# A change to a kernel

A Trainium2 kernel in raw Bass. Each change is traced through the code before it is run; then its result is given, and at the end why.

## The inputs

From the reference program:

~~~python
kernel_name = 'mk_lm_tower_d1_tok_ids768_r4_e3adf7'
~~~

The reference program's inputs, by name, type and shape:

~~~text
x: int32 [32, 128]
itok_BS_0_4999: int32 [32, 128]
mask_BS_i0_1: int32 [32, 128]
pos_BS: int32 [32, 128]
L0_tok_word_table: float32 [30522, 192]
L0_tok_domain_table: float32 [1250, 128]
L0_tok_pos_table: float32 [128, 192]
L0_tok_type_table: float32 [2, 192]
L0_tok_proj_w: float32 [192, 128]
L0_tok_proj_b: float32 [192]
L0_tok_ln_gamma: float32 [192]
L0_tok_ln_beta: float32 [192]
L0_attn_Wqr: float32 [192, 192]
L0_attn_Wqi: float32 [192, 192]
L0_attn_Wkr: float32 [192, 192]
L0_attn_Wki: float32 [192, 192]
L0_attn_Wv: float32 [192, 192]
L0_ffn_ln1_w: float32 [192]
L0_ffn_ln1_b: float32 [192]
L0_ffn_ln2_w: float32 [192]
L0_ffn_ln2_b: float32 [192]
L0_ffn_attn_qkv_w: float32 [192, 576]
L0_ffn_attn_qkv_b: float32 [576]
L0_ffn_attn_proj_w: float32 [192, 192]
L0_ffn_attn_proj_b: float32 [192]
L0_ffn_w_g: float32 [192, 8]
L0_ffn_exp_fc_w: float32 [8, 192, 768]
L0_ffn_exp_fc_b: float32 [8, 1, 768]
L0_ffn_exp_proj_w: float32 [8, 768, 192]
L0_ffn_exp_proj_b: float32 [8, 1, 192]
~~~

## The kernel

This version passes the check below. Parts that the changes do not touch are left out, as marked.

~~~python
from contextlib import ExitStack
import concourse.bass as bass
from concourse import mybir
F32 = mybir.dt.float32
F32R = mybir.dt.float32r
BF16 = mybir.dt.bfloat16
I32 = mybir.dt.int32
U32 = mybir.dt.uint32
ALU = mybir.AluOpType
ACT = mybir.ActivationFunctionType
AX = mybir.AxisListType
SEQS, SEQ, HID = 32, 128, 192
REST = HID - 128
TOKENS = SEQS * SEQ
HEADS, HEAD_DIM = 12, 16
GROUP = 4
GROUPS = SEQS // GROUP
BLOCKS = 3
JOBS = GROUP * BLOCKS
EXPERTS, TOPK, FF = 8, 2, 768
FF_CHUNKS = FF // 128
CAP = (TOPK * 5 * TOKENS) // (4 * EXPERTS)
CAP += CAP % 2
SLOTS = EXPERTS * CAP
# ... lines 25 to 27 left out
WORD_EPS, LN_EPS = 1e-12, 1e-5
STEPS = 16
RING = 3
SCORE_SLOT = {"mag": 2, "cau": 3}
EXP_SLOT = 4
MAG_PROJ = (3, 7, 12, 12, 13, 13, 14, 14, 15)
MAG_VALUE = (9, 14)
CAU_PROJ = (2, 4, 6, 8, 10, 12)
CAU_VALUE = (5, 8, 11, 14)
def back_fills(at):
    fills = [("probT", at)] if 0 <= at < JOBS else []
    return fills + [("ctx", s) for s in range(GROUP) if at == 3 * s + 5]
def magnitude_fills(at):
    fills = back_fills(at - STEPS)
    fills += [("proj", k) for k in range(9) if at == MAG_PROJ[k] - STEPS]
    fills += [("value", k) for k in range(2) if at == MAG_VALUE[k] - STEPS]
    fills += [("domT", 0), ("domT", 1)] if at == 1 - 2 * STEPS else []
# ... lines 45 to 58 stand in the diff
FIRST_PASS, LAST_PASS = -2, 2 * GROUPS + 1
PASSES = range(FIRST_PASS, LAST_PASS + 1)
def group_of(p, away):
    g = p + away
    return g if 0 <= g < 2 * GROUPS else None
def fills_of(p, slot):
    some = []
    for away in (-1, -2, 0, 1, 2):
# ... lines 67 to 73 stand in the diff
    for _slot in range(STEPS):
        for _g, _f in fills_of(_p, _slot):
            PLACE[_g, _f] = (len(PLACE) % RING, len(PLACE) // RING)
FILLS = len(PLACE)
class Phase:
    def __init__(self, sem, name, values_per_fill):
        self.values_per_fill = values_per_fill
        self.high_done = sem(f"{name}_high_done")
        self.scores_full = sem(f"{name}_scores_full")
        self.scores_free = sem(f"{name}_scores_free")
        self.max_done = sem(f"{name}_max_done")
# ... lines 85 to 90 left out
        self.step = {}
        self.sem, self.name = sem, name
    def named(self, what):
        if what not in self.step:
            self.step[what] = self.sem(f"{self.name}_{what}")
        return self.step[what]
def tower_kernel(nc, ids, kinds, word_table, domain_table, pos_table, kind_rows, domain_w, mag_qk, mag_v,
                 causal_qk, causal_qk_b, causal_v, ln_cols, rows, out_w, gate_w, fc_w, fc_b, pj_w, pj_b, out):
    ctx = ExitStack()
    with ctx:
        def sb(name, shape, dt=F32):
            return ctx.enter_context(nc.sbuf_tensor(name, shape, dt))
        def pb(name, shape):
            return ctx.enter_context(nc.psum_tensor(name, shape, F32))
        def sem(name):
            return ctx.enter_context(nc.semaphore(name))
        token_in = nc.dram_tensor("token_in", [TOKENS, 256 + TOPK], F32, kind="Internal").ap()
# ... lines 108 to 110 left out
        resid = sb("resid", [128, SEQS, HID])
        xin = sb("xin", [128, SEQS, HID])
        logits = sb("logits", [128, SEQS, EXPERTS])
# ... lines 114 to 136 left out
        id_all = sb("id_all", [128, 3, SEQS], I32)
        id_now = sb("id_now", [128, 3, GROUP], I32)
        work = sb("work", [128, 4096])
        kind_f = xin[:, :, :].rearrange("p t d -> p (t d)")[0:3, 0:TOKENS]
# ... lines 141 to 151 left out
            k_of = [early(f"k{u}", [128, BLOCKS, GROUP, 2, 128]) for u in range(2)]
        low_hot_at = sb("low_hot", [128, BLOCKS * GROUP * 128], F32R)
        high_hot_at = sb("high_hot", [128, BLOCKS * GROUP * 128], F32R)
        fc_hi = sb("fc_hi", [128, 2, 2, FF], F32R)
        fc_lo = sb("fc_lo", [128, 2, 2, FF], F32R)
        vals_of = [vals[:, :, :, :], work[:, 2560:4096].rearrange("p (s h d) -> p s h d", s=GROUP, h=HEADS)]
        stats = sb("stats", [128, GROUP, 6])
        moments = sb("moments", [128, GROUP, 2])
        rstd = sb("rstd", [128, 6, GROUP])
        o_w = sb("o_w", [128, 2, HID])
        g_w = sb("g_w", [128, 2, EXPERTS])
# ... lines 163 to 169 stand in the diff
        z_stats = sb("z_stats", [128, 6])
        z_moments = sb("z_moments", [128, 2])
        number = work[:, 3840:3968]
        below = sb("below", [128, 128], BF16)
        ones_b = sb("ones_b", [128, 128], BF16)
        one_f = sb("one_f", [128, TOPK * SEQS])
        token_no = work[:, 1472:1536]
        scratch = work[:, 0:1536].rearrange("p (a n) -> p a n", n=256)
        best = scratch[:, 0, :].rearrange("p (t e) -> p t e", e=8)
        best_at = scratch[:, 1, :].bitcast(U32).rearrange("p (t e) -> p t e", e=8)
        choice = sb("choice", [128, TOPK, SEQS])
        hot = scratch[:, 2, :].bitcast(BF16).rearrange("p (t e) -> p t e", e=EXPERTS)
        rank_e = work[:, 768:1280].rearrange("p (t e) -> p t e", e=EXPERTS)
        rank = sb("rank", [128, TOPK, SEQS])
        keep = sb("keep", [128, TOPK, SEQS])
        slot_f = work[:, 1280:1472].rearrange("p (a n) -> p a n", a=3)
# ... lines 186 to 188 left out
        PAIRS_AT_ONCE, HOT_RING = 4, 3
# ... lines 190 to 203 left out
        weight = sb("weight", [128, SEQS, TOPK])
        gap = sb("gap", [128, 3, SEQS])
        fc_bias = sb("fc_bias", [128, EXPERTS, FF_CHUNKS])
        mag = Phase(sem, "mag", 2)
        cau = Phase(sem, "cau", 1)
        phase_of = lambda n: (mag, n) if n < GROUPS else (cau, n - GROUPS)
        ring_full = [sem(f"ring_full{i}") for i in range(RING)]
        ring_free = [sem(f"ring_free{i}") for i in range(RING)]
# ... lines 212 to 298 left out
        def _(sp):
            def load(dst, src, done=const_loaded):
                sp.dma_start(dst, src).then_inc(done, 16)
# ... lines 302 to 336 left out
            sp.wait_ge(cau.pv_done, JOBS * GROUPS + 2)
# ... lines 338 to 351 left out
            for i in range(OUT_RING):
                sp.wait_ge(y_stored[i], 16 * EXPERTS * CAP_TILES // OUT_RING)
            sp.wait_ge(resid_stored, 16 * GROUPS)
        @blk.gpsimd
        def _(pool):
# ... lines 357 to 379 left out
            def power(n, src, dst, eps, p, name):
                k = p.named(name + "_eps")
                gp.tensor_scalar(dst, src, eps, None, ALU.add).then_inc(k, 1)
                pool.wait_ge(k, n + 1)
                gp.tensor_tensor(dst, dst, half[:, 0:dst.shape[1]], ALU.pow).then_inc(p.named(name), 1)
# ... lines 385 to 430 left out
            def move_rows():
                pool.wait_ge(map_ready, 1)
                slots_at_hand(0, slot_src, 0, 0, src_copied)
                pool.wait_ge(rows_stored, 2 * 16 * GROUPS)
# ... lines 435 to 438 left out
                pool.wait_ge(resid_stored, 16 * GROUPS)
# ... lines 440 to 458 left out
                with pool.Fori(1, EXPERTS // 2 - 1, 1) as r:
                    expert(r * 2, 0, True)
                    expert(r * 2 + 1, 1, True)
                expert(EXPERTS - 2, 0, True)
                expert(EXPERTS - 1, 1, False)
            def layer_norm_scales(g):
                n = g
                pool.wait_ge(cau.named("moments"), n + 1)
                power(n, moments[:, :, 1], rstd[:, 0, :], LN_EPS, cau, "first_rstd")
                k = cau.named("second_var")
                pool.wait_ge(cau.named("first_rstd"), n + 1)
                gp.tensor_tensor(rstd[:, 2, :], moments[:, :, 1], rstd[:, 0, :], ALU.mult).then_inc(k, 1)
                pool.wait_ge(k, 2 * n + 1)
                gp.tensor_tensor(rstd[:, 3, :], rstd[:, 2, :], rstd[:, 0, :], ALU.mult).then_inc(k, 1)
                pool.wait_ge(k, 2 * n + 2)
                power(n, rstd[:, 3, :], rstd[:, 1, :], LN_EPS, cau, "second_rstd")
            def z_scale(g, s):
                n = GROUP * g + s
                pool.wait_ge(cau.named("z_moments"), n + 1)
                power(n, z_moments[:, 1:2], rstd[:, 4, 0:1], LN_EPS, cau, "z_rstd")
            def keep_z(g, s):
                n = GROUP * g + s
                gp.tensor_tensor(resid[:, n, :], resid[:, n, :], xin[:, n, :], ALU.add
                                 ).then_inc(cau.named("resid_added"), 1)
                pool.wait_ge(cau.named("resid_added"), n + 1)
                pool.wait_ge(z_ready, n + 1)
                gp.tensor_copy(xin[:, n, :], z[:, s % 2, :]).then_inc(z_kept, 1)
            def one_pass(p):
                ready, before, coming, fetched = (group_of(p, away) for away in (-1, -2, 2, 3))
# ... lines 488 to 497 stand in the diff
                        layer_norm_scales(coming - GROUPS)
                    if fetched is not None and fetched < GROUPS:
                        gather_step(fetched, slot)
            for p in range(FIRST_PASS - 1, LAST_PASS + 1):
                one_pass(p)
            pool.wait_ge(cau.pv_done, JOBS * GROUPS + 2)
            gp.iota(number, pattern=[[1, 128]], base=0, channel_multiplier=0,
                    allow_small_or_imprecise_dtypes=True)
            gp.iota(token_no, pattern=[[0, TOPK], [128, SEQS]], base=1, channel_multiplier=1,
                    allow_small_or_imprecise_dtypes=True)
            gp.iota(spare_row[:, :], pattern=[[0, EXPERTS], [128, CAP_TILES]], base=TOKENS + 1, channel_multiplier=1,
# ... lines 509 to 511 left out
        def _(pe):
            for i in range(RING):
                pe.sem_inc(ring_free[i], 1)
            for p in (mag, cau):
# ... lines 516 to 518 left out
            def transpose(dst, src, n=128):
                return pe.transpose(dst, src, ident[0:n, 0:n])
            def split_product(dst, x, w_cols, v, begun=None):
                pairs = ((x[0], w_cols[0]), (x[0], w_cols[1]), (x[1], w_cols[0]), (x[2], w_cols[2]),
                         (x[2], w_cols[3]))
                for k, (a, w) in enumerate(pairs):
                    lhs, rhs = (a, w) if v else (w, a)
                    last = pe.matmul(dst, lhs, rhs, start=(k == 0), stop=(k == 4))
                    if begun is not None and k == 0:
                        last.then_inc(begun, 1)
                return last
            def taken_out(n, *fills):
                last = {}
                for f in fills:
                    i, use = PLACE[n, f]
                    last[i] = max(last.get(i, 0), use)
                for i, use in last.items():
                    pe.wait_ge(ring_free[i], use + 2)
            def fill(number, f):
                p, g = phase_of(number)
                i, n = PLACE[number, f]
                kind, s = f
                pe.wait_ge(ring_free[i], n + 1)
                dst = ps_ring[:, i, :]
                if kind == "xT":
                    pe.wait_ge(p.x_ready, GROUP * g + 2 * s + 2)
                    for t in range(2):
                        for c in range(2):
                            last = transpose(dst[:, 256 * t + 128 * c:256 * t + 128 * c + 128],
                                             xn[:, 2 * s + t, 128 * c:128 * c + 128])
                elif kind == "proj":
                    m, b = divmod(s, 3)
                    if s == 0:
                        taken_out(number, ("xT", 0), ("xT", 1))
                        if p is cau and g == 0:
                            pe.wait_ge(cau_w_split, 2)
                    col = slice(128 * b, 128 * b + 128)
                    last = split_product(dst, (x_hi[:, 0, :], x_lo[:, :], x_hi[:, 1, :]),
                                         (w_hi[:, 0, m, col], w_lo[:, 0, m, col], w_hi[:, 1, m, col],
                                          w_lo[:, 1, m, col]), False)
                elif kind == "value":
                    for t in range(p.values_per_fill):
                        k = 128 * (p.values_per_fill * s + t)
                        tok = slice(k, k + 128)
                        last = split_product(dst[:, HID * t:HID * t + HID],
                                             (x_hi[:, 0, tok], x_lo[:, tok], x_hi[:, 1, tok]),
                                             (v_hi[:, 0, :], v_lo[:, 0, :], v_hi[:, 1, :], v_lo[:, 1, :]), True)
                elif kind == "domT":
                    pe.wait_ge(dom_got, 16 * GROUP * (g + 1))
                    for t in range(2):
                        last = transpose(dst[:, 128 * t:128 * t + 128], got_dom[:, 2 * s + t, :])
                elif kind == "embed":
                    taken_out(number, ("domT", s))
                    pe.wait_ge(p.named("kinds_done"), 1)
                    for t in (2 * s, 2 * s + 1):
                        o = HID * (t % 2)
                        k = 128 * (GROUP * g + t)
                        pe.matmul(dst[:, o:o + HID], dom_t[:, t, :], dom_w[:, :], start=True, stop=False)
                        last = pe.matmul(dst[:, o:o + HID], kind_f[:, k:k + 128], kind_w[:, :],
                                         start=False, stop=True)
                elif kind == "ctxT":
                    pe.wait_ge(p.named("ctx_dup"), GROUP * g + s + 1)
                    transpose(dst[:, 0:128], ctx_n[:, 0:128])
                    last = transpose(dst[:, 128:256], ctx_n[:, 128:256])
                elif kind == "out":
                    taken_out(number, ("ctxT", s))
                    pe.matmul(dst[:, 0:HID], ctxn_t[:, 0, :], o_w[:, 0, :], start=True, stop=False)
                    last = pe.matmul(dst[:, 0:HID], ctxn_t[0:REST, 1, :], o_w[0:REST, 1, :],
                                     start=False, stop=True)
                elif kind == "zT":
                    pe.wait_ge(z_ready, GROUP * g + s + 1)
# ... lines 590 to 603 stand in the diff
                        last = transpose(dst[:, 128 * h:128 * h + 128], probs[:, s, h, :])
                elif kind == "ctx":
                    pe.wait_ge(p.ctx_copied, GROUP * g + s + 2)
                    for b in range(BLOCKS):
                        last = transpose(dst[:, 128 * b:128 * b + 128], ctx_t[:, b, :])
                last.then_inc(ring_full[i], 1)
            def scores(number, j):
                p, g = phase_of(number)
                q, k = q_of[number % 2], k_of[number % 2]
                s, b = divmod(j, 3)
                if j == 0:
                    taken_out(number, *[("proj", n) for n in range(9 if p is mag else 6)])
                for pair in range(2):
                    pe.wait_ge(p.scores_free, 2 * (JOBS * g + j) + pair + 1)
                    if p is cau and g == 0 and j == 0:
                        pe.wait_ge(mag.scores_free, 2 * JOBS * GROUPS + 2)
                    for h in (2 * pair, 2 * pair + 1):
                        r = slice(32 * h, 32 * h + 32)
                        if p is mag:
# ... lines 623 to 628 left out
            def values_product(number, j):
                p, g = phase_of(number)
                s, b = divmod(j, 3)
                i, n = PLACE[number, ("probT", j)]
                pe.wait_ge(ring_free[i], n + 2)
                if b == 0:
                    pe.wait_ge(p.ctx_copied, GROUP * g + s + 1)
                for h in range(4):
                    last = pe.matmul(ps_ctx[32 * h:32 * h + 32, 128 * b:128 * b + 128],
                                     vals_of[number % 2][:, s, 4 * b + h, :], prob_t[:, j % 2, h, :],
                                     start=True, stop=True, skip_group_check=True)
                last.then_inc(p.pv_done, 1)
            def one_pass(p):
                now, ready = group_of(p, 0), group_of(p, -1)
                for slot in range(STEPS):
                    fills = fills_of(p, slot)
                    if ready is not None and slot < JOBS:
                        fill(*fills.pop(0))
                    if now is not None and 0 <= slot - SCORE_SLOT[phase_of(now)[0].name] < JOBS:
                        scores(now, slot - SCORE_SLOT[phase_of(now)[0].name])
                    if ready is not None and 1 <= slot <= JOBS:
                        values_product(ready, slot - 1)
                    for n, f in fills:
# ... lines 652 to 663 left out
            for q in range(chunks):
                pe.wait_ge(hots_made, q + 1)
                k, at = divmod(q, chunks // TOPK)
# ... lines 667 to 678 left out
            def turn_x(e, c):
                t0, nt = CHUNKS[c]
                pe.wait_ge(x_loaded[c], e * (16 * nt) + 16 * nt)
                for m in range(t0 // 2, (t0 + nt) // 2):
                    i, n = turn_place(e, m)
                    pe.wait_ge(ex_turn_free[i], n + 1)
                    for t in (2 * m, 2 * m + 1):
                        for part in range(2):
                            at = 256 * (t % 2) + 128 * part
# ... lines 688 to 690 left out
            def first_layer(u, e, c):
# ... lines 692 to 697 left out
                tok = slice(0, 128 * nt)
                for f_ in range(FF_CHUNKS):
                    i = f_ % FC_RING
                    pe.wait_ge(gelu_done[i], e * 6 + 2 * c + f_ // FC_RING + 1)
                    col = slice(128 * f_, 128 * f_ + 128)
                    split_product(ps_scores[:, i, tok], (x_hi[:, 0, tok], x_lo[:, tok], x_hi[:, 1, tok]),
# ... lines 704 to 706 left out
            def second_layer(r, u, e, c):
# ... lines 708 to 712 left out
                for t in range(t0, t0 + nt):
                    i, n = y_place(e, t)
                    pe.wait_ge(y_free[i], n + 1)
                    tok = slice(128 * (t - t0), 128 * (t - t0) + 128)
                    for f_ in range(FF_CHUNKS):
                        last = pe.matmul(ps_y[i][:, 0:HID], hidden[:, c % 2, f_, tok], pj_w_sb[:, u, f_, :],
# ... lines 719 to 733 left out
            with pe.Fori(0, EXPERTS // 2 - 1, 1) as r:
                expert(r, 0, True)
                expert(r, 1, True)
            expert(EXPERTS // 2 - 1, 0, True)
            expert(EXPERTS // 2 - 1, 1, False)
        @blk.scalar
        def _(act):
            sc = nc.scalar
            def split_weights_high(loaded, done, m):
                act.wait_ge(loaded, 6 * 16)
                raw_qk, raw_v = raw_weights(m)
                sc.activation(w_hi[:, :, 0:m, :], raw_qk, ACT.Copy).then_inc(done, 1)
                sc.activation(v_hi[:, :, :], raw_v, ACT.Copy).then_inc(done, 1)
            def fill(number, f):
                p, g = phase_of(number)
# ... lines 749 to 755 stand in the diff
                tok = slice(128 * s, 128 * s + 128)
                if kind == "xT":
                    two = slice(256 * s, 256 * s + 256)
                    by_chunk = src.rearrange("p (s c t) -> p c s t", s=2, c=2)
                    if p is mag:
                        sc.activation(x_hi[:, :, two].rearrange("p c (s t) -> p c s t", s=2), by_chunk,
                                      ACT.Copy).then_inc(p.high_done, 1)
                    else:
                        if s > 0:
                            fi, fn = PLACE[number, ("xT", s - 1)]
                            act.wait_ge(ring_free[fi], fn + 2)
                        for c in range(2):
                            last = sc.activation(x_full[:, c, :].rearrange("p (s t) -> p s t", s=2),
                                                 by_chunk[:, c, :, :], ACT.Identity, bias=ln_c[:, 2 + c:3 + c],
                                                 scale=ln_c[:, c:c + 1])
                        last.then_inc(p.high_done, 1)
                elif kind == "proj":
                    m, b = divmod(s, 3)
                    q, k = q_of[number % 2], k_of[number % 2]
                    view = src.rearrange("p (s k) -> p s k", s=GROUP)
                    if p is mag:
                        sc.activation(q[:, b, :, :] if m == 0 else k[:, b, :, m - 1, :], view, ACT.Copy
                                      ).then_inc(ring_free[i], 1)
                    else:
                        if g >= 2:
                            act.wait_ge(cau.scores_full, 2 * JOBS * (g - 1))
                        sc.activation(q[:, b, :, :] if m == 0 else k[:, b, :, 0, :], view, ACT.Identity,
                                      bias=qk_b[:, s:s + 1]).then_inc(ring_free[i], 1)
                elif kind == "value":
                    if g >= 2:
                        act.wait_ge(mag.pv_done, JOBS * (g - 2) + 3 * (2 * s + 1) + 3 + 2)
                    sc.activation(vals_of[number % 2][:, 2 * s:2 * s + 2, :, 0:HEAD_DIM],
                                  src[:, 0:2 * HID].rearrange("p (s h d) -> p s h d", s=2, h=HEADS),
                                  ACT.Copy).then_inc(ring_free[i], 1)
                elif kind == "domT":
                    sc.activation(dom_t[:, 2 * s:2 * s + 2, :], src[:, 0:256].rearrange("p (s t) -> p s t", s=2),
                                  ACT.Copy).then_inc(ring_free[i], 1)
                elif kind == "ctxT":
                    sc.activation(ctxn_t, src[:, 0:256].rearrange("p (c t) -> p c t", c=2),
                                  ACT.Copy).then_inc(ring_free[i], 1)
                elif kind == "zT":
                    sc.activation(z_t[:, 0, tok], src[:, 0:128], ACT.Identity, bias=ln_c[:, 6:7],
# ... lines 798 to 806 stand in the diff
                                  ACT.Exp if p is mag else ACT.Copy).then_inc(ring_free[i], 1)
            def squares(g, j):
                act.wait_ge(mag.max_done, JOBS * g + j + 1)
                for pair in range(2):
                    act.wait_ge(mag.scores_full, 2 * (JOBS * g + j) + pair + 1)
                    h = slice(2 * pair, 2 * pair + 2)
                    sc.activation(square[:, j % 2, h, :, :].rearrange("p h m k -> p h (m k)"),
                                  ps_scores[:, h, 0:256], ACT.Square).then_inc(mag.scores_free, 1)
            def roots(g, s):
                act.wait_ge(mag.max_done, JOBS * g + 3 * s + 3 + 2)
                sc.activation(row_root[:, s, :], row_max[:, s, :], ACT.Sqrt, scale=1.0 / HEAD_DIM
                              ).then_inc(mag.named("max_root_done"), 1)
                for j in range(3 * s, 3 * s + 3):
                    sc.activation(probs[:, j, :, :], probs[:, j, :, :], ACT.Sqrt, scale=1.0 / HEAD_DIM
                                  ).then_inc(mag.named("root_done"), 1)
            def causal_exponentials(g, j):
                s, b = divmod(j, 3)
                act.wait_ge(cau.scores_free, 2 * (JOBS * g + j) + 2 + 2)
                for h in range(4):
                    last = sc.activation(probs[:, j, h, :], probs[:, j, h, :], ACT.Exp,
                                         bias=neg_max[:, s, 4 * b + h:4 * b + h + 1], scale=-1.0)
                last.then_inc(cau.shifted, 1)
            def copy_ctx(p, gb, s):
                act.wait_ge(p.pv_done, JOBS * gb + 3 * s + 3 + 2)
                sc.activation(ctx_t[:, :, :], ps_ctx[:, 0:384].rearrange("p (b q) -> p b q", b=3),
                              ACT.Copy).then_inc(p.ctx_copied, 1)
            def one_pass(p):
                now, ready = group_of(p, 0), group_of(p, -1)
                for slot in range(STEPS):
                    fills = fills_of(p, slot)
                    if ready is not None and slot < JOBS:
                        fill(*fills.pop(0))
                    if now is not None and now < GROUPS and 0 <= slot - SCORE_SLOT["mag"] < JOBS:
                        squares(now, slot - SCORE_SLOT["mag"])
                    if now is not None and now < GROUPS and slot >= 12:
                        roots(now, slot - 12)
                    if now is not None and now >= GROUPS and 0 <= slot - EXP_SLOT < JOBS:
                        causal_exponentials(now - GROUPS, slot - EXP_SLOT)
                    for n, f in fills:
                        fill(n, f)
                    if ready is not None and slot >= 3 and slot % 3 == 0 and slot // 3 <= GROUP:
                        copy_ctx(*phase_of(ready), slot // 3 - 1)
                if p == GROUPS - 2:
                    for f in (("proj", 8), ("value", 1)):
                        i, n = PLACE[GROUPS - 1, f]
# ... lines 852 to 858 left out
            sc.activation(gap[:, 1, :], gap[:, 0, :], ACT.Exp).then_inc(gap_exp, 1)
            for q in range(TOPK * SEQS // PAIRS_AT_ONCE):
                act.wait_ge(ones_made, q + 1)
                for j in range(PAIRS_AT_ONCE):
                    c = PAIRS_AT_ONCE * q + j
                    last = sc.activation(high_hot[:, q % HOT_RING, j, :], high_one[:, q % HOT_RING, j, :], ACT.Copy,
                                         scale=token_no[:, c:c + 1])
                last.then_inc(hots_made, 1)
            def expert_weights_high(e, u):
                act.wait_ge(raw_loaded, 48 * e + 48)
                apart(act)
                sc.activation(fc_hi[:, u, :, :], raw_fc, ACT.Copy).then_inc(fc_high, 1)
# ... lines 871 to 904 left out
            act.wait_ge(bias_loaded, 16 * (1 + EXPERTS))
# ... lines 906 to 913 left out
        def _(dve):
# ... lines 915 to 927 left out
            def fill(number, fl):
                p, g = phase_of(number)
                i, n = PLACE[number, fl]
                kind, s = fl
                src = ps_ring[:, i, :]
                free = ring_free[i]
                two = slice(256 * s, 256 * s + 256)
                hl = slice(REST, 128)
                if kind == "xT":
                    dve.wait_ge(p.high_done, 2 * g + s + 1)
                    if p is mag:
# ... lines 939 to 942 left out
                        ve.tensor_tensor(halves(x_hi[hl, 1, two]), by_chunk[hl, 1, :, :],
                                         halves(f(x_hi[hl, 1, two])), ALU.subtract).then_inc(free, 1)
                    else:
# ... lines 946 to 948 left out
                        ve.tensor_tensor(x_hi[hl, 1, two], x_full[hl, 1, :], f(x_hi[hl, 1, two]),
                                         ALU.subtract).then_inc(free, 1)
                elif kind == "proj" and p is mag and s in DVE_PROJ:
                    dve.wait_ge(ring_full[i], n + 1)
                    m, b = divmod(s, 3)
                    q, k = q_of[number % 2], k_of[number % 2]
                    ve.tensor_copy(q[:, b, :, :] if m == 0 else k[:, b, :, m - 1, :],
                                   src.rearrange("p (s k) -> p s k", s=GROUP)).then_inc(free, 1)
                elif kind == "value" and p is cau:
                    dve.wait_ge(ring_full[i], n + 1)
                    old, old_g = phase_of(number - 2)
                    dve.wait_ge(old.pv_done, JOBS * old_g + 3 * s + 3 + 2)
                    ve.tensor_tensor(vals_of[number % 2][:, s, :, 0:HEAD_DIM],
                                     src[:, 0:HID].rearrange("p (h d) -> p h d", h=HEADS),
                                     row_c[:, 2, :].rearrange("p (h d) -> p h d", h=HEADS),
                                     ALU.add).then_inc(free, 1)
                elif kind == "embed":
                    dve.wait_ge(ring_full[i], n + 1)
                    pair = got_word[:, 2 * s:2 * s + 2, :]
                    ve.tensor_tensor(pair, src[:, 0:2 * HID].rearrange("p (s d) -> p s d", s=2), pair,
                                     ALU.add).then_inc(free, 1)
                elif kind == "ctx":
                    t = GROUP * g + s
                    dve.wait_ge(ring_full[i], n + 1)
                    v = src[:, 0:384].rearrange("p (h x) -> p h x", x=32)
                    ve.reciprocal(recip[:, :], v[:, :, HEAD_DIM]).then_inc(p.recip_done, 1)
                    dve.wait_ge(p.recip_done, t + 1)
                    ve.tensor_tensor(ctx_n[:, 0:HID].rearrange("p (h d) -> p h d", h=HEADS), v[:, :, 0:HEAD_DIM],
                                     recip[:, :].unsqueeze(2).to_broadcast([128, HEADS, HEAD_DIM]),
                                     ALU.mult).then_inc(free, 1)
                    dve.wait_ge(free, n + 2)
                    if p is mag:
                        ve.tensor_tensor(resid[:, t, :], resid[:, t, :], ctx_n[:, 0:HID], ALU.add
                                         ).then_inc(p.ctx_done, 1)
                    else:
                        ve.tensor_copy(ctx_n[:, HID:256], ctx_n[:, 128:HID]).then_inc(p.named("ctx_dup"), 1)
                elif kind == "out":
                    t = GROUP * g + s
                    dve.wait_ge(ring_full[i], n + 1)
                    ve.tensor_tensor(out_b, src[:, 0:HID], row_c[:, 3, :], ALU.add).then_inc(free, 1)
                    dve.wait_ge(free, n + 2)
                    ve.tensor_tensor(xin[:, t, :], xin[:, t, :], out_b, ALU.add
                                     ).then_inc(p.named("layer_sum"), 1)
                    dve.wait_ge(p.named("layer_sum"), t + 1)
# ... lines 993 to 1003 stand in the diff
                dve.wait_ge(p.named("z_moments"), t + 1)
                dve.wait_ge(z_used, t + 1)
                dve.wait_ge(z_kept, t + 1)
                ve.tensor_scalar(z[:, s % 2, :], xin[:, t, :], z_moments[:, 0:1], rstd[:, 4, 0:1],
                                 ALU.subtract, ALU.mult).then_inc(z_ready, 1)
            def maxima(number, j):
                p, g = phase_of(number)
                s, b = divmod(j, 3)
                if number > 0:
                    i, n = PLACE[number - 1, ("probT", j)]
                    dve.wait_ge(ring_full[i], n + 1)
                for pair in range(2):
                    if p is mag:
                        dve.wait_ge(mag.scores_free, 2 * (JOBS * g + j) + pair + 1 + 2)
                    else:
                        dve.wait_ge(cau.scores_full, 2 * (JOBS * g + j) + pair + 1)
                    for h in (2 * pair, 2 * pair + 1):
                        if p is mag:
                            last = ve.tensor_tensor_reduce(out=probs[:, j, h, :], in0=square[:, j % 2, h, 0, :],
                                                           in1=square[:, j % 2, h, 1, :], scale=1.0,
                                                           scalar=-3.0e38, op0=ALU.add, op1=ALU.max,
                                                           accum_out=row_max[:, s, 4 * b + h:4 * b + h + 1])
                        else:
                            last = ve.tensor_tensor_reduce(out=probs[:, j, h, :], in0=ps_scores[:, h, 0:128],
                                                           in1=causal[:, :], scale=-(HEAD_DIM ** -0.5),
                                                           scalar=3.0e38, op0=ALU.add, op1=ALU.min,
                                                           accum_out=neg_max[:, s, 4 * b + h:4 * b + h + 1])
                    if p is cau:
                        last.then_inc(cau.scores_free, 1)
                if p is mag:
# ... lines 1034 to 1049 left out
            def group_moments(p, src, g, name):
                for s in range(GROUP):
                    last = ve.bn_stats(stats[:, s, :], src(s))
                last.then_inc(p.named(name + "_stats"), 1)
                dve.wait_ge(p.named(name + "_stats"), g + 1)
                for s in range(GROUP):
                    last = ve.bn_aggr(moments[:, s, :], stats[:, s, :])
                last.then_inc(p.named(name), 1)
            def scale_tile(dst, src, s, r):
                return ve.tensor_scalar(dst, src, moments[:, s, 0:1], rstd[:, r, s:s + 1], ALU.subtract, ALU.mult)
            def dup_view(a):
                return a.unsqueeze(1).to_broadcast([128, 2, REST])
            def embedding_step(g, slot):
# ... lines 1063 to 1065 left out
                elif slot == 4:
                    i, n = PLACE[g, ("embed", 1)]
                    dve.wait_ge(ring_free[i], n + 2)
# ... lines 1069 to 1075 left out
                elif slot in (7, 8):
                    i_row, op, src = ((0, ALU.mult, got_word[:, :, :]), (1, ALU.add, tiles))[slot - 7]
# ... lines 1078 to 1083 left out
                elif slot in (12, 13):
# ... lines 1085 to 1093 left out
            def x_free(number):
                if number > 0:
                    i, n = PLACE[number - 1, ("xT", 1)]
                    dve.wait_ge(ring_full[i], n + 1)
            def causal_input_step(g, slot):
                stats_done, in_done = cau.named("moments_stats"), cau.named("x_in")
# ... lines 1100 to 1105 left out
                elif slot == 4:
                    dve.wait_ge(stats_done, 2 * g + 2)
                    for s in range(GROUP):
                        last = ve.bn_aggr(moments[:, s, :], stats[:, s, :])
                    last.then_inc(cau.named("moments"), 1)
                elif slot in (7, 8):
                    if slot == 7:
                        dve.wait_ge(cau.named("moments"), g + 1)
                        dve.wait_ge(cau.named("first_rstd"), g + 1)
                    for s in (2 * (slot - 7), 2 * (slot - 7) + 1):
                        last = scale_tile(xin[:, GROUP * g + s, :], resid[:, GROUP * g + s, :], s, 0)
                    last.then_inc(in_done, 1)
                elif slot in (10, 11):
                    if slot == 10:
                        dve.wait_ge(in_done, 2 * g + 2)
                        dve.wait_ge(cau.named("second_rstd"), g + 1)
                        x_free(GROUPS + g)
                    for s in (2 * (slot - 10), 2 * (slot - 10) + 1):
                        t = GROUP * g + s
                        r = rstd[:, 1, s:s + 1]
                        ve.tensor_scalar(xn[:, s, 0:128], xin[:, t, 0:128], r, None, ALU.mult)
                        ve.tensor_scalar(xn[:, s, 128:256].rearrange("p (c d) -> p c d", c=2),
                                         dup_view(xin[:, t, 128:HID]), r, None, ALU.mult).then_inc(cau.x_ready, 1)
            count = [0]
            def step(ins):
# ... lines 1131 to 1150 stand in the diff
                        fill(n, fl)
                    if now is not None and now < GROUPS and slot >= 13:
                        for j in range(3 * (slot - 13), 3 * (slot - 13) + 3):
                            shift_rows(now, j)
# ... lines 1155 to 1162 stand in the diff
                        causal_input_step(coming - GROUPS, slot)
                if p == GROUPS - 2:
                    split_weights_low(cau_w_loaded, cau_w_high, cau_w_split, 2)
# ... lines 1166 to 1172 stand in the diff
                pairs = TOPK * SEQS
                dve.wait_ge(number_made, 1)
                ve.tensor_tensor(hot[:, :, :], number[:, 0:EXPERTS].unsqueeze(1).to_broadcast([128, pairs, EXPERTS]),
                                 chosen.unsqueeze(2).to_broadcast([128, pairs, EXPERTS]),
                                 ALU.is_equal).then_inc(hot_ready, 1)
                dve.wait_ge(gap_exp, 1)
                step(ve.tensor_scalar(gap[:, 2, :], gap[:, 1, :], 1.0, None, ALU.add))
                step(ve.reciprocal(weight[:, :, 0], gap[:, 2, :]))
                ve.tensor_tensor(weight[:, :, 1], gap[:, 1, :], weight[:, :, 0], ALU.mult).then_inc(weights_made, 1)
                dve.wait_ge(ranked, 1)
                dve.wait_ge(hot_ready, 1)
                total = ps_scores[:, 1, :].rearrange("p (t e) -> p t e", e=EXPERTS)
                for e in range(EXPERTS):
                    last = ve.tensor_tensor_scan(rank_e[:, :, e], one_f[:, :], total[:, :, e], 0.0,
                                                 ALU.mult, ALU.add)
                step(last)
                step(ve.tensor_tensor(rank_e[:, :, :], rank_e[:, :, :], total, ALU.subtract))
                step(ve.tensor_tensor(rank_e[:, :, :], rank_e[:, :, :],
                                      ps_scores[:, 0, :].rearrange("p (t e) -> p t e", e=EXPERTS), ALU.add))
                step(ve.tensor_tensor(rank_e[:, :, :], rank_e[:, :, :], hot[:, :, :], ALU.mult))
                ranks = rank[:, :, :].rearrange("p k t -> p (k t)")
                keeps = keep[:, :, :].rearrange("p k t -> p (k t)")
                step(ve.tensor_reduce(ranks, rank_e[:, :, :], AX.X, ALU.add))
                step(ve.tensor_scalar(keeps, ranks, float(CAP), None, ALU.is_lt))
                step(ve.tensor_scalar(slot_f[:, 0, :], keeps, -float(SLOTS), float(SLOTS), ALU.mult, ALU.add))
                step(ve.tensor_tensor(slot_f[:, 0, :], slot_f[:, 0, :], ranks, ALU.add))
                step(ve.scalar_tensor_tensor(out=slot_f[:, 0, :], in0=chosen, scalar=float(CAP),
                                             in1=slot_f[:, 0, :], op0=ALU.mult, op1=ALU.add))
                low_i, high_i, low, high = at_i[:, 0, :], at_i[:, 1, :], at_f[:, 0, :], at_f[:, 1, :]
                step(ve.tensor_copy(at_i[:, 2, :], slot_f[:, 0, :]))
                step(ve.tensor_scalar(low_i, at_i[:, 2, :], LOW - 1, None, ALU.bitwise_and))
                step(ve.tensor_scalar(high_i, at_i[:, 2, :], LOW.bit_length() - 1, None, ALU.logical_shift_right))
                step(ve.tensor_copy(low, low_i))
                step(ve.tensor_copy(high, high_i))
                for q in range(pairs // PAIRS_AT_ONCE):
                    if q >= HOT_RING:
                        dve.wait_ge(hots_used, q - HOT_RING + 1)
                    some = slice(PAIRS_AT_ONCE * q, PAIRS_AT_ONCE * (q + 1))
                    ve.tensor_tensor(low_hot[:, q % HOT_RING, :, :],
                                     number.unsqueeze(1).to_broadcast([128, PAIRS_AT_ONCE, LOW]),
                                     low[:, some].unsqueeze(2).to_broadcast([128, PAIRS_AT_ONCE, LOW]), ALU.is_equal)
                    ve.tensor_tensor(high_one[:, q % HOT_RING, :, :],
                                     number[:, 0:HIGH].unsqueeze(1).to_broadcast([128, PAIRS_AT_ONCE, HIGH]),
                                     high[:, some].unsqueeze(2).to_broadcast([128, PAIRS_AT_ONCE, HIGH]),
# ... lines 1217 to 1219 left out
                step(ve.tensor_copy(second, ps_scores[:, 3, 0:HIGH]))
                step(ve.tensor_tensor(token, second, ps_scores[:, 2, 0:HIGH], ALU.add))
# ... lines 1222 to 1227 left out
            def experts():
                dve.wait_ge(bias_loaded, 16 * (1 + EXPERTS))
# ... lines 1230 to 1234 left out
                def take_weights(e, u, c):
                    t0, nt = CHUNKS[c]
                    dve.wait_ge(x_loaded[c], e * (16 * nt) + 16 * nt)
                    first, second = slot_x[c][:, :, 256], slot_x[c][:, :, 257]
                    new, second_here = row_w[:, 0, 0:nt], slot_second[:, bass.ds(e * CAP_TILES + t0, nt)]
                    ve.tensor_tensor(new, second, first, ALU.subtract).then_inc(slot_w_step, 1)
# ... lines 1241 to 1245 left out
                    ve.tensor_tensor(slot_w[:, u, t0:t0 + nt], new, first, ALU.add).then_inc(slot_w_made, 1)
                def split_x(e, u, c):
# ... lines 1248 to 1250 left out
                    for m in range(t0 // 2, (t0 + nt) // 2):
                        tok = slice(128 * (2 * m - t0), 128 * (2 * m - t0) + 256)
                        dve.wait_ge(ex_whole, e * (CAP_TILES // 2) + m + 1)
                        ve.tensor_copy(x_hi[:, :, tok], x_full[:, :, :]).then_inc(ex_high, 1)
# ... lines 1255 to 1308 left out
def kernel(**inputs):
# ... lines 1310 to 1313 left out
    tok, attn, ffn = "L0_tok_", "L0_attn_", "L0_ffn_"
# ... lines 1315 to 1356 left out
~~~

## The check

Each version is built for the chip and then run in the instruction-level simulator with its race detector on. The run must end, and the outputs must be finite and agree with the reference within bounds. A version can fail by a data race, a semaphore race, a deadlock, NaN or inf, wrong values, a read of memory that it has not written, or a refusal by the build. The simulator fills memory that was never written with NaN and refuses most reads of bytes that still belong to an earlier tile. The race detector takes semaphore waits and drains, with what follows from them, as order. Queue order serves between TensorE's matmuls and transposes, except in the row-tile case below; on another engine it does not order a compute instruction's write after an earlier compute instruction's read, whatever the distance. It also counts as data races, when nothing orders them, two engines on one PSUM bank and 32-partition quadrant, reads included; two matmuls from different row tiles of one tiling mode into one bank and quadrant; and two Pool instructions in which different Q7 cores both read or both write the same 16 partitions, the cores being counted from each operand's start partition. A wait on an engine's compute instruction covers its earlier compute instructions. Most reads of SBUF or PSUM bytes last written under another tensor's name are refused, padding included.

## Change 1, to the kernel above

~~~diff
--- before.py
+++ after.py
@@ -45,14 +45,16 @@
     fills += [("embed", 0)] if at == 2 - 2 * STEPS else []
     fills += [("embed", 1)] if at == 3 - 2 * STEPS else []
     return fills + [("xT", k) for k in range(2) if at == k - STEPS]
-def causal_fills(at):
+LAGS = {"ctxT": 6, "out": 7, "scale": 8, "norm": 9, "zT": 10, "keep": 10, "logits": 11}
+LAST_LAGS = {"ctxT": 7, "out": 9, "scale": 10, "norm": 12, "zT": 13, "keep": 13, "logits": 15}
+def due(number, what, at):
+    k = at - (LAST_LAGS if number == 2 * GROUPS - 1 else LAGS)[what]
+    return k // 3 if k % 3 == 0 and 0 <= k // 3 < GROUP else None
+def causal_fills(number, at):
     fills = back_fills(at - STEPS)
-    for s in range(GROUP):
-        fills += [("ctxT", s)] if at == STEPS + 3 * s + 6 else []
-        fills += [("out", s)] if at == STEPS + 3 * s + 7 else []
-        fills += [("zT", s)] if at == STEPS + 3 * s + 10 else []
-    fills += [("logits", 0)] if at == 2 * STEPS + 4 else []
-    fills += [("logitsT", 0)] if at == 2 * STEPS + 5 else []
+    for what in ("ctxT", "out", "zT", "logits"):
+        s = due(number, what, at - STEPS)
+        fills += [(what, s)] if s is not None else []
     fills += [("proj", k) for k in range(6) if at == CAU_PROJ[k] - STEPS]
     fills += [("value", k) for k in range(4) if at == CAU_VALUE[k] - STEPS]
     return fills + [("xT", k) for k in range(2) if at == k - STEPS]
@@ -67,7 +69,7 @@
         g = group_of(p, away)
         if g is not None:
             at = STEPS * (p - g) + slot
-            some += [(g, f) for f in (magnitude_fills if g < GROUPS else causal_fills)(at)]
+            some += [(g, f) for f in (magnitude_fills(at) if g < GROUPS else causal_fills(g, at))]
     return some
 PLACE = {}
 for _p in PASSES:
@@ -163,7 +165,6 @@
         z = sb("z", [128, 2, HID])
         z_t = sb("z_t", [128, 2, GROUP * 128])
         dom_t = z_t[:, 0, :].rearrange("p (s t) -> p s t", s=GROUP)
-        gate_t = work[0:EXPERTS, 1536:2048]
         ctxn_t = work[:, 2048:2304].rearrange("p (c t) -> p c t", c=2)
         out_b = work[:, 2304:2304 + HID]
         x_full = sb("x_full", [128, 2, 256])
@@ -488,10 +489,10 @@
                 for slot in range(STEPS):
                     for n, at in ((ready, slot), (before, slot + STEPS)):
                         if n is not None and n >= GROUPS:
-                            if at >= 8 and (at - 8) % 3 == 0 and (at - 8) // 3 < GROUP:
-                                z_scale(n - GROUPS, (at - 8) // 3)
-                            if at >= 10 and (at - 10) % 3 == 0 and (at - 10) // 3 < GROUP:
-                                keep_z(n - GROUPS, (at - 10) // 3)
+                            if due(n, "scale", at) is not None:
+                                z_scale(n - GROUPS, due(n, "scale", at))
+                            if due(n, "keep", at) is not None:
+                                keep_z(n - GROUPS, due(n, "keep", at))
                     if coming is not None and coming < GROUPS:
                         embedding_norm(coming, slot)
                     elif coming is not None and slot == 6:
@@ -590,14 +591,11 @@
                     transpose(dst[:, 0:128], z[:, s % 2, 0:128])
                     last = transpose(dst[0:REST, 128:256], z[:, s % 2, 128:HID])
                 elif kind == "logits":
-                    taken_out(number, ("zT", GROUP - 1))
-                    pe.matmul(dst[0:EXPERTS, :], g_w[:, 0, :], z_t[:, 0, :], start=True, stop=False)
-                    last = pe.matmul(dst[0:EXPERTS, :], g_w[0:REST, 1, :], z_t[0:REST, 1, :],
+                    taken_out(number, ("zT", s))
+                    tok = slice(128 * s, 128 * s + 128)
+                    pe.matmul(dst[:, 0:EXPERTS], z_t[:, 0, tok], g_w[:, 0, :], start=True, stop=False)
+                    last = pe.matmul(dst[:, 0:EXPERTS], z_t[0:REST, 1, tok], g_w[0:REST, 1, :],
                                      start=False, stop=True)
-                elif kind == "logitsT":
-                    taken_out(number, ("logits", s))
-                    for t in range(GROUP):
-                        last = transpose(dst[:, 8 * t:8 * t + 8], gate_t[:, 128 * t:128 * t + 128], EXPERTS)
                 elif kind == "probT":
                     pe.wait_ge(p.shifted, JOBS * g + s + 1)
                     for h in range(4):
@@ -749,7 +747,7 @@
                 i, n = PLACE[number, f]
                 kind, s = f
                 src = ps_ring[:, i, :]
-                if kind in ("embed", "out", "logitsT", "ctx") or (kind == "value" and p is cau) or (
+                if kind in ("embed", "out", "logits", "ctx") or (kind == "value" and p is cau) or (
                         kind == "proj" and p is mag and s in DVE_PROJ):
                     return
                 act.wait_ge(ring_full[i], n + 1)
@@ -798,9 +796,6 @@
                                   scale=ln_c[:, 4:5]).then_inc(z_used, 1)
                     sc.activation(z_t[0:REST, 1, tok], src[0:REST, 128:256], ACT.Identity,
                                   bias=ln_c[0:REST, 7:8], scale=ln_c[0:REST, 5:6]).then_inc(ring_free[i], 1)
-                elif kind == "logits":
-                    sc.activation(gate_t, src[0:EXPERTS, :],
-                                  ACT.Copy).then_inc(ring_free[i], 1)
                 elif kind == "probT":
                     act.wait_ge(p.pv_done, JOBS * g + s + 1)
                     sc.activation(prob_t[:, s % 2, :, :], src.rearrange("p (h q) -> p h q", h=4),
@@ -993,11 +988,14 @@
                     ve.bn_stats(z_stats[:, :], xin[:, t, :]).then_inc(p.named("z_stats"), 1)
                     dve.wait_ge(p.named("z_stats"), t + 1)
                     ve.bn_aggr(z_moments[:, :], z_stats[:, :]).then_inc(p.named("z_moments"), 1)
-                elif kind == "logitsT":
+                elif kind == "logits":
+                    t = GROUP * g + s
                     dve.wait_ge(ring_full[i], n + 1)
-                    ve.tensor_copy(logits[:, GROUP * g:GROUP * g + GROUP, :],
-                                   src[:, 0:GROUP * EXPERTS].rearrange("p (t e) -> p t e", t=GROUP)
-                                   ).then_inc(free, 1)
+                    ve.tensor_copy(logits[:, t, :], src[:, 0:EXPERTS]).then_inc(free, 1)
+                    dve.wait_ge(free, n + 2)
+                    ve.max(best[:, t, :], logits[:, t, :]).then_inc(p.named("best"), 1)
+                    dve.wait_ge(p.named("best"), t + 1)
+                    ve.max_index(best_at[:, t, :], best[:, t, :], logits[:, t, :]).then_inc(p.named("ordered"), 1)
             def normalise_z(p, gb, s):
                 t = GROUP * gb + s
                 dve.wait_ge(p.named("z_rstd"), t + 1)
@@ -1131,20 +1129,9 @@
                 count[0] += 1
                 ins.then_inc(route, 1)
                 dve.wait_ge(route, count[0])
-            def order_experts(first, end):
-                for t in range(first, end):
-                    last = ve.max(best[:, t, :], logits[:, t, :])
-                step(last)
-                for t in range(first, end):
-                    last = ve.max_index(best_at[:, t, :], best[:, t, :], logits[:, t, :])
-                step(last)
             def one_pass(p):
                 now, ready, coming, before = (group_of(p, away) for away in (0, -1, 2, -2))
                 for slot in range(STEPS):
-                    if p == LAST_PASS - 1 and slot == 6:
-                        i, n = PLACE[2 * GROUPS - 2, ("logitsT", 0)]
-                        dve.wait_ge(ring_free[i], n + 2)
-                        order_experts(0, SEQS - GROUP)
                     if now is not None and 0 <= slot - SCORE_SLOT[phase_of(now)[0].name] < JOBS:
                         maxima(now, slot - SCORE_SLOT[phase_of(now)[0].name])
                     for n, fl in fills_of(p, slot):
@@ -1155,8 +1142,8 @@
                     if ready is not None and ready < GROUPS and 2 <= slot < 5:
                         shift_rows(ready, slot + 7)
                     for n, at in ((ready, slot), (before, slot + STEPS)):
-                        if n is not None and n >= GROUPS and at >= 9 and (at - 9) % 3 == 0 and (at - 9) // 3 < GROUP:
-                            normalise_z(cau, n - GROUPS, (at - 9) // 3)
+                        if n is not None and n >= GROUPS and due(n, "norm", at) is not None:
+                            normalise_z(cau, n - GROUPS, due(n, "norm", at))
                     if coming is not None and coming < GROUPS:
                         embedding_step(coming, slot)
                     elif coming is not None:
@@ -1166,7 +1153,7 @@
             def route_tokens():
                 for i in range(RING):
                     dve.wait_ge(ring_free[i], (FILLS - i - 1) // RING + 1 + 1)
-                order_experts(SEQS - GROUP, SEQS)
+                dve.wait_ge(cau.named("ordered"), SEQS)
                 ve.tensor_tensor(gap[:, 0, :], best[:, :, 1], best[:, :, 0], ALU.subtract).then_inc(gap_ready, 1)
                 step(ve.tensor_copy(choice[:, :, :], best_at[:, :, 0:TOPK].rearrange("p t k -> p k t")))
                 chosen = choice[:, :, :].rearrange("p k t -> p (k t)")
~~~

### Trace

1. Hunks in order.
   - Fill schedule: adds `LAGS`, `LAST_LAGS` and `due`. `causal_fills(number, at)` replaces `logitsT` and makes four `logits` fills per group. `PLACE` and `FILLS` are recomputed from it.
   - `fills_of`: passes the group number.
   - `gate_t` (work[0:8, 1536:2048]) is removed.
   - Pool: `z_scale` and `keep_z` follow `due`.
   - PE: `logits` becomes [128 tokens, 8] per tile in a ring bank; `logitsT` is gone.
   - ACT: skips `logits`; its copy to `gate_t` is gone.
   - DVE: `logits` copies 8 columns, then runs `max` and `max_index` with the new semaphores `cau_best` and `cau_ordered`.
   - DVE: `order_experts` and its early call are removed, `normalise_z` follows `due`, and `route_tokens` waits on `ordered` for 32.

2. New PE operands. `pe.matmul(dst[:, 0:EXPERTS], z_t[:, 0, tok], g_w[:, 0, :], ...)` has K=128, M=128 and N=8. The second has K=64 (`0:REST`), accumulating in the same 8 columns. Output is 128 partitions by 8 fp32 in one bank. `taken_out(number, ("zT", s))` waits until ACT has drained zT(s), and that increment sits on ACT's second write of `z_t`, so both halves are present. Shapes and the read-after-write hold.

3. Rewriting `z_t`: could ACT overwrite a token slice for group g+1 while PE still reads it for logits? ACT's zT waits `ring_full` of its own fill, which PE increments after all earlier PE work. Normal zT(0) of the next group is 26 slots after its base, while logits(3) of the present group is at 20. The skill's tensor engine page says matmuls start and complete in program order, so the wait covers the earlier read.

4. New DVE chain. `tensor_copy(logits[:, t, :])` increments `free`, and `dve.wait_ge(free, n + 2)` follows. `max` increments `best`, waited at t+1. `max_index` then increments `ordered`. Values of t run 0, 1, ... 31. For group 14 the logits fall at pass 15 slots 11, 14 and pass 16 slots 1, 4. For group 15 they fall at pass 16 slot 15 and pass 17 slots 2, 5, 8. The count stays in order, and `ordered` reaches 32, as `route_tokens` asks. Each `max` row is 8 wide. Other early users of work[:, 0:512] are in left-out lines, so nothing is concluded about them.

5. Does `fills.pop(0)` still take probT? `fills_of` visits away = -1 first, and `back_fills` puts probT first. For slots 0 to 11 the first entry remains probT. PE, ACT and DVE all walk the same list, so ring numbering agrees.

6. The last group (number 15, ready at pass 16) uses `LAST_LAGS`. By tile s:
   - ctx at 5, 8, 11, 14
   - ctxT at 7, 10, 13, 16
   - out at 9, 12, 15, 18
   - scale at 10, 13, 16, 19
   - norm at 12, 15, 18, 21
   - zT and keep at 13, 16, 19, 22
   - logits at 15, 18, 21, 24

   The final value 24 is pass 17 slot 8, within `LAST_PASS`.

7. `ctx_n`: ctx(1) at 8 now precedes out(0) at 9. Is DVE's rewrite of `ctx_n` ordered after PE's ctxT(0) read? DVE waits `ring_full` of ctx(1), which PE issues at slot 8 after ctxT(0) at slot 7. That wait covers the read. `ctxn_t` is alike: ACT's ctxT(1) at 10 waits on a PE fill issued after out(0) at 9.

8. `z_moments` is one buffer, `sb("z_moments", [128, 2])`. Its writer is DVE's `ve.bn_aggr(z_moments[:, :], z_stats[:, :])` in the out fill. Its readers are Pool's `z_scale` (`z_moments[:, 1:2]`) and DVE's `normalise_z` (`z_moments[:, 0:1]`). With the normal lags, out(0)=7, scale(0)=8, norm(0)=9 and out(1)=10. Then `normalise_z(0)` waits `z_rstd` >= t+1 before bn_aggr(1), so Pool's read is finished first.

9. Same places for group 15: out(0)=9, scale(0)=10, out(1)=12, norm(0)=12. In DVE's slot 12 the loop `for n, fl in fills_of(p, slot)` runs `fill` before the `normalise_z` loop. So out(1), t=29, runs before `normalise_z` for t=28. Waits on DVE between bn_aggr(28) and bn_aggr(29) are: ring fills from PE, `recip_done`, `free`, `layer_sum` and `z_stats`. Is any of them downstream of Pool's `z_scale` for t=28? Its increments are `z_rstd_eps` (waited by Pool) and `z_rstd` (waited by `normalise_z`, later). PE's ctx, ctxT and out fills depend on ACT and DVE copies, not on this Pool step. Group 14 helps no further: its last norm is at 18, pass 16 slot 2, so its `z_rstd` wait reaches only 28 and t=28 needs 29. DVE's write of `z_moments` for t=29 is therefore unordered with Pool's read of the variance for t=28. That is a data race.

10. Values: even with a fast Pool, `normalise_z` for t=28 may then subtract the mean of t=29, since `bn_aggr` for t=29 is ahead of it on DVE. The z of that tile is certainly wrong. The same holds at slots 15 (out(2), norm(1)) and 18 (out(3), norm(2)).

11. `rstd[:, 4, 0:1]`: Pool's slot 13 issues `z_scale(1)` before `keep_z(0)`. Only `keep_z(0)` waits `z_ready` for t=28. So Pool's rewrite of rstd row 4 is also unordered with DVE's read of it in `normalise_z(0)`. In normal groups keep(0)=10 precedes scale(1)=11, which orders it. This is a second race of the same cause.

12. Does it hang? `normalise_z(0)` needs `z_rstd` 29, and `z_used` and `z_kept` from t-1 at the latest, each given by already issued steps. No cycle appears.

13. Weighing: the hunks for ordinary groups close. In the last group the stretched norm lag of 12 meets out(1) at 12 on single-buffered `z_moments` and `rstd` row 4. The unordered DVE write against Pool's read should be flagged on any schedule, before the outputs are compared, so the wrong mean ranks second. The forecast is a data race.

Verdict before the run: it fails with a data race (chance of passing: 4 in 100).

### Result

The version failed with a data race.

~~~text
RaceCondition: Single-core race (core 0)
WRITE(z_moments) without proper synchronization with prior op READ(z_moments) which is Pool instruction #317, but this WRITE is only synchronized with Pool instructions through #314.
Prior Instruction I-940 :  PL TensorScalarPtr wait:S[cau_z_moments]>=29 out=[dt.float32@rstd_set+16:[[24, 128], [1, 1]]] in=[dt.float32@z_moments_set+1:[[2, 128], [1, 1]], 0.00001] op0=AluOpType.add reverse0=False op1=AluOpType.bypass reverse1=False apply_transpose=False is_tensor_scalar_addr=False is_scalar_tensor_tensor=False is_tensor_tensor_scan=False negate_second_output=False  update:S[cau_z_rstd_eps]++1
Current Instruction I-14716 : DVE BNStatsAggregate wait:S[cau_z_stats]>=30 out=[dt.float32@z_moments_set:[[2, 128], [1, 2]]] in=[dt.float32@z_stats_set:[[6, 128], [1, 6]]]  update:S[cau_z_moments]++1
~~~

## Trying a fix

Step 9 found this: the Pool read of `z_moments` at count 29 is tile 28's `z_scale`; the DVE `BNStatsAggregate` after `cau_z_stats` 30 is tile 29's write. `LAST_LAGS` must put norm before the next `out`, which also closes steps 10 and 11.

~~~diff
--- before.py
+++ after.py
@@ -47,5 +47,5 @@
     return fills + [("xT", k) for k in range(2) if at == k - STEPS]
 LAGS = {"ctxT": 6, "out": 7, "scale": 8, "norm": 9, "zT": 10, "keep": 10, "logits": 11}
-LAST_LAGS = {"ctxT": 7, "out": 9, "scale": 10, "norm": 12, "zT": 13, "keep": 13, "logits": 15}
+LAST_LAGS = {"ctxT": 7, "out": 9, "scale": 10, "norm": 11, "zT": 13, "keep": 13, "logits": 15}
 def due(number, what, at):
     k = at - (LAST_LAGS if number == 2 * GROUPS - 1 else LAGS)[what]
~~~

Norm now falls at 11, 14, 17 and 20, before `out` at 12, 15 and 18. Its `z_rstd` wait orders `bn_aggr` after Pool's read, and `z_scale`'s `z_moments` wait covers the earlier norm read of `rstd` row 4. Scale at 10, and `zT` and keep at 13, still supply norm without a cycle. Fill places do not change. A second fault in the stretched tail or the routing code remains possible, but passing is likely. Chance of passing: 84 in 100.

The patched version passed the check.

The run confirms that norm at 11 ends the race and that no further fault shows in the check; the patched version was not run on a chip. The patch cures the fault. It shortens the lag from scale to norm in the last group from two slots to one and keeps the rest of the change. Running the `normalise_z` loop ahead of the fills in DVE's slot would be another place to mend; it was not run.

## Why change 1 failed

The rule that decides the case is that a write needs a wait covering the other engine's earlier read. It comes from the check's message; the architecture page of the Trainium skill likewise calls unsynchronised access by two engines a real hazard. Before the change every group had norm(0)=9 ahead of out(1)=10, so DVE waited on `z_rstd` first.

A chip could be harmed: by the code's own order, `bn_aggr` for t=29 is ahead of `normalise_z` for t=28, which may then subtract the mean of t=29 even if Pool is fast (values not run).

The trace in hindsight. Step 9 decided it. Recounted and sound: group 14 gives `z_rstd` only up to 28; logits at 15, 18, 21, 24; the repeats at 15 and 18 in step 10; scale(1)=13 issued before keep(0)=13 in step 11.

Step 12's "from t-1" rests on the starting counts of `z_used` and `z_kept`, which are left out. Step 4 left open the other users of the `best` bytes; the patched version keeps those lines, so the simulator finds no fault there. Step 11's second race on `rstd` row 4 was never reported by a run. The patched version keeps scale(1) ahead of keep(0) at 13, but norm(0)=11 now comes before out(1)=12 on DVE, so Pool's wait on `z_moments` covers that read.

To carry over. When a schedule's lags are stretched for one group, compare each lag of a single buffer's last reader with the next tile's writer lag (here norm 12 against out 9+3), and where they tie, read the issue order inside the slot on every engine. Slots order nothing between engines, and on an engine other than TensorE queue order does not order a compute instruction's write after an earlier compute instruction's read either, so in both cases also find the wait or drain that covers the read.
